# A change to a kernel

A Trainium2 kernel in raw Bass. Each change is traced through the code before it is run; then its result is given, and at the end why.

## The inputs

From the reference program:

~~~python
kernel_name = 'mk_adaln_d1_jaxref_r8_3e5533'
~~~

The reference program's inputs, by name, type and shape:

~~~text
L0_attn_x: float32 [2, 1024, 128]
L0_attn_Wq: float32 [256, 128]
L0_attn_Wk: float32 [256, 128]
L0_attn_Wv: float32 [1024, 128]
L0_attn_Wk_enc: float32 [256, 128]
L0_attn_Wv_enc: float32 [1024, 128]
L0_attn_Wout: float32 [128, 1024]
L0_ffn_W1: float32 [8, 128, 512]
L0_ffn_b1: float32 [8, 512]
L0_ffn_W2: float32 [8, 512, 128]
L0_ffn_b2: float32 [8, 128]
L0_ffn_Wr: float32 [128, 8]
L0_ffn_br: float32 [8]
L0_c: float32 [2, 128]
L0_wmod: float32 [128, 768]
~~~

## The kernel

This version passes the check below. Parts that the changes do not touch are left out, as marked.

~~~python
from contextlib import ExitStack
import concourse.bass as bass
from concourse import mybir
F32 = mybir.dt.float32
F16 = mybir.dt.float16
BF16 = mybir.dt.bfloat16
ACT = mybir.ActivationFunctionType
ALU = mybir.AluOpType
AX = mybir.AxisListType
P = 128
B, N, D = 2, 1024, 128
H, FD, HD = 16, 16, 64
ENC = 64
E, PF = 8, 512
PT = PF // P
TILES = B * N // P
BT = N // P
PAIRS = H // 2
NP = B * PAIRS
CH = 4
CT = TILES // CH
VW = 130
VROW = 2 * (BT + 1) * VW
# ... lines 24 to 27 left out
A_BUFS = 5
S_BUFS = 2
LAG = 4
PI = 4
def _units():
    first = lambda s: [(0, 512, s, 0, 0), (512, 384, s, 1, 128), (896, 128, s, 3, 384)]
    full = lambda s, j: [(0, 512, s, j, 512), (512, 512, s, j + 1, 512)]
    last = lambda s: [(0, 512, s, 4, 512), (512, 384, s, 5, 640), (896, 128, s, 7, 896)]
# ... lines 36 to 38 left out
UNITS = _units()
NU = len(UNITS)
# ... lines 41 to 44 left out
GROUPS = [(0, 0), (1, 0), (0, 1), (1, 1)]
def adaln_block(nc, x, wqkT, wvT, woT, w1, b1T, w2, b2, wr, br, cT, wmod, ident, half_count, index_order, out):
    ctx = ExitStack()
    with ctx:
        def sb(name, shape, dt):
            return ctx.enter_context(nc.sbuf_tensor(name, shape, dt))
        def sem(name):
            return ctx.enter_context(nc.semaphore(name))
        xs = sb("xs", [P, TILES, D], F32)
        hTf = sb("hTf", [P, TILES * P], F32)
# ... lines 55 to 58 left out
        WA = 3 * 256 + 3 * 1024
        wah = sb("wah", [P, WA], F16)
        wal = sb("wal", [P, WA], F16)
        Q0, K0, KE0, V0, VE0, O0 = 0, 256, 512, 768, 768 + 1024, 768 + 2048
        w1h = sb("w1h", [P, E, PF], F16)
        w1l = sb("w1l", [P, E, PF], F16)
        w2h = sb("w2h", [P, E, PT, D], F16)
        w2l = sb("w2l", [P, E, PT, D], F16)
        C = sb("C", [P, NP, BT, 2, HD + 1], F32)
        vst = sb("vst", [P, 2, PAIRS, 2 * VW], F16)
        id32 = sb("id32", [P, P], F32)
        arena = sb("arena", [P, 49152 // 4], F32)
        def view(byte, shape, dt):
            n = 1
            for s in shape:
                n *= s
            size = n * (4 if dt == F32 else 2)
            a = arena[:, byte // 4:(byte + size) // 4]
            if dt != F32:
                a = a.bitcast(dt)
            if len(shape) > 1:
                names = "abcd"[:len(shape)]
                a = a.rearrange(f"p ({' '.join(names)}) -> p {' '.join(names)}",
                                **{n_: s for n_, s in zip(names, shape)})
            return a
        xn = view(0, [TILES, D], F32)
# ... lines 85 to 91 stand in the diff
        SLOT = 2 * (N + 2 * N + P + VROW)
        SLOT0 = 49152 - 1024 - 2 * SLOT
        qS = [view(SLOT0 + SLOT * i, [N], F16) for i in range(2)]
# ... lines 95 to 102 stand in the diff
        Glo = [view(16384 + 4096 * i, [PT, 512], F16) for i in range(2)]
        acc = view(32768, [TILES, D], F32)
        kenc_sb = hTf[:, 0:N].bitcast(F16).rearrange("p (b c s g t) -> p b c s g t", b=B, c=2, s=2, g=2)
        kenc = [[[kenc_sb[:, b, part, s] for s in range(2)] for part in range(2)] for b in range(B)]
        vencst = sb("vencst", [P, B, PAIRS, VW], F16)
        stats = view(31744, [TILES, 6], F32)
        mv = sb("mv", [P, TILES, 2], F32)
        rs = sb("rs", [P, 4, TILES], F32)
        cs = sb("cs", [P, B], F32)
# ... lines 112 to 114 left out
        gate = sb("gate", [P, 4, P], F32)
        gtmp = view(8192 + WA * 4 + 6 * D * 4, [4, P], F32)
        hc = sb("hc", [P, BT], F32)
        sqb = sb("sqb", [P, 1], F32)
        zr = view(18432, [NP, BT, 2], F32)
# ... lines 120 to 134 left out
        ps = ctx.enter_context(nc.psum_tensor("ps", [P, 8, 512], F32))
        Sb = [ps[:, 2 * i:2 * i + 2, :].rearrange("p a b -> p (a b)") for i in range(2)]
        sQ = nc.dram_tensor("scratch_q", [B, P, PAIRS, N], F16, kind="Internal").ap()
        sK = nc.dram_tensor("scratch_k", [B, P, PAIRS, N], F16, kind="Internal").ap()
        sKE = nc.dram_tensor("scratch_k_enc", [B, P, PAIRS, P], F16, kind="Internal").ap()
        sV = nc.dram_tensor("scratch_v", [NP, P, VROW], F16, kind="Internal").ap()
        ld_c = sem("c_loaded"); ld_wm = sem("wmod_loaded"); ld_id = sem("identity_loaded"); ld_hc = sem("half_counts_loaded"); ld_x = [sem(f"x_loaded{q}") for q in range(CH)]; ld_wa = sem("attn_weights_loaded")
        ld_w1 = sem("w1_loaded"); ld_w2 = sem("w2_loaded"); ld_k = sem("consts_loaded"); ld_b2 = sem("b2_loaded")
        silu_done = sem("silu_done"); scb_done = sem("silu_broadcast")
        mod_ps = sem("mod_products"); mod_out = sem("modulation_banks_read")
        gate_step = sem("gate_step"); gate_done = sem("gate_done")
# ... lines 146 to 153 stand in the diff
        prj_free = sem("projection_bank_free")
        v_stored = [sem("v_stored_even"), sem("v_stored_odd")]; stacked = [sem("stacked_batch0"), sem("stacked_batch1")]
        enc_ps = sem("enc_products"); enc_hi = sem("enc_hi"); enc_lo = sem("enc_lo")
        slot = [sem("slot0_loaded"), sem("slot1_loaded")]
        s_ready = sem("scores_ready");
        sq_done = sem("squared"); mk_done = sem("masked"); lo_done = sem("a_lo_done"); lo_pool = sem("a_lo_done_by_pool")
# ... lines 160 to 166 stand in the diff
        up_ps = sem("up_products"); g_ok = sem("gelu_done"); glo = sem("gelu_lo"); up_free = sem("g_buffer_free")
        dn_ps = sem("down_products"); acc_done = sem("accumulated"); b2_ps = sem("b2_products"); b2_zeroed = sem("b2_blocks_zeroed"); b2_read = sem("b2_part_read")
        fin_done = sem("final_done"); out_done = sem("out_stored"); fstep = sem("final_step")
        prj_c = sem("running_sums_out"); count_done = sem("half_counts_in_C"); chain = sem("vector_chain"); z0 = sem("den_ready"); dn_free = sem("down_bank_free")
        def part_at(name, c, g):
            return plain[name][:, bass.ds(c // 2, 1), g, bass.ds((c % 2) * 512, 512)].rearrange("p a t -> p (a t)")
# ... lines 173 to 178 stand in the diff
            sp.dma_start(cs[:], cT).then_inc(ld_c, 16)
            sp.dma_start(hc[:], half_count).then_inc(ld_hc, 16)
            for q in range(4):
                sp.dma_start(xs[:, CT * q:CT * q + CT, :],
                             x[CT * q:CT * q + CT].rearrange("t p d -> p t d")).then_inc(ld_x[q], 16)
            sp.dma_start(wms, wmod).then_inc(ld_wm, 16)
            sp.dma_start(id32[:], ident).then_inc(ld_id, 16)
# ... lines 186 to 192 stand in the diff
            def store_v(t):
                sp.wait_ge(v_out, 2 * (t + 1) + 2)
                b, at = t // BT, 2 * VW * (t % BT)
                sp.dma_start(sV[PAIRS * b:PAIRS * (b + 1), :, at:at + 2 * VW].rearrange("n p v -> p n v"),
                             vst[:, t % 2]).then_inc(v_stored[t % 2], 16)
            def store_encoder_keys(b, s, r):
                to = sKE[b, 64 * s + 16 * r:64 * s + 16 * r + 16].rearrange("i (k g) t -> k i (g t)", g=2)
                sp.dma_start(to, kenc[b][r // 2][s][64 * s:64 * s + 64].rearrange("p g t -> p (g t)")).then_inc(enc_stored, 16)
            def store_encoder_values(b, s):
# ... lines 202 to 220 stand in the diff
                                       (kS[hf][:, 2 * N:], sKE, slice(0, P))):
                    at = src[bass.ds(n // PAIRS, 1), rows, bass.ds(n % PAIRS, 1), :]
                    sp.dma_start(dst, at.rearrange("a p n t -> (a p) (n t)")).then_inc(slot[hf], 16)
# ... lines 224 to 236 stand in the diff
            with sp.Fori(0, NP // 2 - 1) as it:
                for hf in range(2):
                    sp.wait_ge(av_done, it * (2 * NU) + (NU * (hf + 1) + A_BUFS))
                    load(it * 2 + (hf + 2), hf)
            sp.wait_ge(b2_zeroed, 1)
            for i in range(4):
                sp.dma_start(b2s[32 * i:32 * i + E, i, :], b2).then_inc(ld_b2, 16)
            with sp.Fori(0, CH) as c:
                sp.wait_ge(fin_done, c + 1)
                sp.dma_start(out[bass.ds(c * CT, CT)].rearrange("t p d -> p t d"), acc[:, bass.ds(c * CT, CT), :]).then_inc(out_done, 16)
            sp.wait_ge(out_done, 16 * CH)
        @block.gpsimd
        def _(gp):
            for hf in range(2):
                gp.memset(vst[:, hf].rearrange("p a (s v) -> p a s v", s=2)[:, :, :, HD:HD + 1], 1.0)
                gp.memset(vencst[:, hf, :, HD:HD + 1], 1.0)
                gp.memset(vencst[:, hf, :, VW - 1:VW], 0.0)
                gp.memset(vst[:, hf].rearrange("p a (s v) -> p a s v", s=2)[:, :, :, VW - 1:VW], 0.0)
# ... lines 255 to 261 stand in the diff
            def store_stack(b):
                for name, dst, rows in (("qh", sQ, (0, 2)), ("ql", sQ, (1, 3)), ("kh", sK, (0, 1)), ("kl", sK, (2, 3))):
                    for s in range(2):
                        for r in rows:
                            to = dst[b, 64 * s + 16 * r:64 * s + 16 * r + 16].rearrange("i (k g) t -> k i (g t)", g=2)
                            gp.dma_start(to, plain[name][64 * s:64 * s + 64, b].rearrange("p g t -> p (g t)"))\
                              .then_inc(stacked[b], 16)
            gp.wait_ge(scan_done, B)
# ... lines 270 to 284 stand in the diff
                gp.memset(vS[hf][64:P, 2 * VW * BT:2 * VW * BT + VW], 0.0)
                last = gp.memset(vS[hf][0:64, 2 * VW * BT + VW:VROW], 0.0)
            last.then_inc(slot_zeroed, 1)
            def tri(ap, blocks):
                return nc.gpsimd.affine_select(out=ap, in_=ap, compare_op=ALU.is_ge, fill=0.0, base=0,
                                               pattern=[[0, blocks], [1, P]], channel_multiplier=-1)
            def squared(it, k):
                gp.wait_ge(sq_done, it * IU + (k + 1))
                gp.sem_inc(pool_turn, 1)
            with gp.Fori(0, NP // PI) as it:
                for k in range(IU):
                    a = A32[k % A_BUFS]
                    kk = k % NU
                    if kk == 0:
                        squared(it, k)
                        gp.tensor_scalar(a, a, 1.0, 0.5, ALU.mult, ALU.add).then_inc(mk_done, 1)
                    elif kk == 3:
                        squared(it, k)
                        tri(a.rearrange("p (b c) -> p b c", b=4)[:, :, 0:P], 4).then_inc(mk_done, 1)
                    elif kk in POOL_LOW:
                        squared(it, k)
                        hi = a.bitcast(BF16).rearrange("p (n two) -> p n two", two=2)[:, :, 1]
                        gp.tensor_tensor(Alo[k % A_BUFS], a, hi, ALU.subtract).then_inc(lo_pool, 1)
                    elif kk in MASKED:
# ... lines 309 to 325 stand in the diff
            nc.scalar.activation(scT[:], cs[:], ACT.Silu).then_inc(silu_done, 1)
            def stddev(k):
                act.wait_ge(var_done, k)
                nc.scalar.activation(rs[:, 1, :], rs[:, 0, :], ACT.Sqrt).then_inc(std_done, 1)
            def hidden_hi(k):
                with act.Fori(0, CH) as c:
                    act.wait_ge(hTf_done, CH * k + c + 1)
                    nc.scalar.activation(hh[:, bass.ds(c * 512, 512)], hTf[:, bass.ds(c * 512, 512)], ACT.Copy).then_inc(hh_done, 1)
            stddev(1)
            act.wait_ge(ld_wa, 48)
            nc.scalar.activation(wah[:], wst, ACT.Copy).then_inc(wa_hi, 1)
# ... lines 337 to 341 left out
            for b in range(B):
                act.wait_ge(enc_ps, 2 * b + 1)
                for s in range(2):
                    nc.scalar.activation(kenc_sb[:, b, 0, s, :, 64 * s:64 * s + 64],
                                         ps[:, 4 + 2 * b, 0:128].rearrange("p (g t) -> p g t", g=2), ACT.Copy).then_inc(enc_hi, 1)
                act.wait_ge(enc_ps, 2 * b + 2)
                for s in range(2):
                    nc.scalar.activation(vencst[64 * s:64 * s + 64, b, :, 0:HD],
                                         ps[64 * s:64 * s + 64, 5 + 2 * b, :].rearrange("p (a e) -> p a e", e=HD), ACT.Copy).then_inc(enc_hi, 1)
            act.wait_ge(setup_done, 1)
            act.wait_ge(clo_done, B)
            act.wait_ge(count_done, 1)
            act.sem_inc(prj_c, 2)
            with act.Fori(0, CH) as c:
# ... lines 356 to 375 stand in the diff
                    act.wait_ge(s_ready, it * IU + (k + 1))
# ... lines 377 to 387 stand in the diff
            nc.scalar.activation(rk.rearrange("p t e -> p (t e)"), rk.rearrange("p t e -> p (t e)"), ACT.Exp).then_inc(exp_done, 1)
            nc.scalar.preload_act_table(ACT.Gelu_apprx_tanh)
            act.wait_ge(ld_k, 16 * 4)
            act.sem_inc(g_ok, PT)
            with act.Fori(0, CH) as c:
                for e in range(E):
                    act.wait_ge(dn_ps, c * E + (e + 1))
                    for pt in range(PT):
                        act.wait_ge(up_ps, c * (E * PT) + (e * PT + pt + 1))
                        nc.scalar.activation(G[e % 2][:, pt, :], ps[:, pt, :], ACT.Gelu_apprx_tanh,
                                             bias=b1s[:, e, pt:pt + 1]).then_inc(g_ok, 1)
        @block.vector
        def _(v):
            step = [0]
            def link(ins):
                step[0] += 1
# ... lines 404 to 412 stand in the diff
                if k == 0:
                    for t in range(TILES):
# ... lines 415 to 422 stand in the diff
                v.wait_ge(var_done, k + 1)
                v.wait_ge(std_done, k + 1)
                link(nc.vector.reciprocal(rs[:, 2, :], rs[:, 1, :]))
                link(nc.vector.tensor_tensor(rs[:, 3, :], rs[:, 2, :], rs[:, 2, :], ALU.mult))
                link(nc.vector.tensor_tensor(rs[:, 3, :], rs[:, 3, :], rs[:, 0, :], ALU.mult))
# ... lines 428 to 443 stand in the diff
                with v.Fori(0, CH) as c:
                    v.wait_ge(hh_done, CH * k + c + 1)
                    nc.vector.tensor_tensor(hl[:, bass.ds(c * 512, 512)], hTf[:, bass.ds(c * 512, 512)],
                                            hh[:, bass.ds(c * 512, 512)], ALU.subtract).then_inc(hl_done, 1)
            statistics(0)
            normalise(0, xn)
            v.wait_ge(mod_ps, 1)
            nc.vector.tensor_copy(modT[:].rearrange("p m b -> p (m b)"), ps[:, 6, 0:8])
            link(nc.vector.tensor_copy(gate[:].rearrange("p m d -> p (m d)"), ps[:, 7, :]))
            v.sem_inc(mod_out, 1)
            for m in (1, 3):
                last = nc.vector.tensor_scalar(modT[:, m, :], modT[:, m, :], 1.0, None, ALU.add)
# ... lines 456 to 472 left out
            for b in range(B):
                v.wait_ge(enc_hi, 4 * b + 2)
                for s in range(2):
                    last = nc.vector.tensor_tensor(kenc_sb[:, b, 1, s, :, 64 * s:64 * s + 64],
# ... lines 477 to 480 left out
                for s in range(2):
                    last = nc.vector.tensor_tensor(vencst[64 * s:64 * s + 64, b, :, HD + 1:2 * HD + 1],
# ... lines 483 to 486 left out
            with v.Fori(0, CH) as c:
                for u in range(4):
                    v.wait_ge(prj_hi, c * 4 + (u + 1))
                    hi = part_at(("qh", "kh")[u // 2], c, u % 2)
                    lo = part_at(("ql", "kl")[u // 2], c, u % 2)
# ... lines 492 to 501 left out
            def low(it, k):
# ... lines 503 to 510 left out
                hi = a.bitcast(BF16).rearrange("p (n two) -> p n two", two=2)[:, :, 1]
                nc.vector.tensor_tensor(Alo[k % A_BUFS], a, hi, ALU.subtract).then_inc(lo_done, 1)
            def evacuate(it, k):
                v.wait_ge(av_done, it * IU + (k + 1 + A_BUFS))
                for s, half in DONE_AFTER[k % NU]:
                    acc_c = C[:, bass.ds(it * PI + k // NU, 1), 4 * half:4 * half + 4, s, :].rearrange("p a t e -> p (a t) e")
                    y = ps[:, 4 + 2 * s + half, 0:4 * (HD + 1)].rearrange("p (t e) -> p t e", t=4)
                    nc.vector.tensor_tensor(acc_c, y, acc_c, ALU.add).then_inc(y_free, 1)
            v.sem_inc(y_free, 4)
            with v.Fori(0, NP // PI) as it:
                for k in range(IU):
                    low(it, k)
# ... lines 523 to 547 stand in the diff
            hidden_lo(1)
            v.wait_ge(ld_k, 16 * 4)
            v.wait_ge(sc_ps, CH)
            every = lambda ap: ap[:, :, None].to_broadcast([P, TILES, E])
            orders = order[:, None, :].to_broadcast([P, TILES, E])
            link(nc.vector.tensor_tensor(sco, ps[:, 6, 0:TILES * E].rearrange("p (t e) -> p t e", e=E),
                                         brs[:, None, :].to_broadcast([P, TILES, E]), ALU.add))
            def pick(scores, chosen, peak):
# ... lines 556 to 574 left out
            with v.Fori(0, CH) as c:
                def accumulate(e):
                    v.wait_ge(dn_ps, c * E + (e + 1) + 2)
                    v.wait_ge(dn_free, c * E + (e + 2))
                    for i in range(CT):
# ... lines 580 to 582 left out
                        if e == 0:
                            last = nc.vector.tensor_scalar(at, y, weight, None, ALU.mult)
                        else:
                            last = nc.vector.scalar_tensor_tensor(out=at, in0=y, scalar=weight, in1=at,
                                                                  op0=ALU.mult, op1=ALU.add)
                    last.then_inc(dn_free, 1)
                for e in range(E):
                    for j in range(2):
                        v.wait_ge(g_ok, c * (E * PT) + (e * PT + 2 * j + 2 + PT))
                        g = G[e % 2][:, 2 * j:2 * j + 2, :]
                        hi = g.bitcast(BF16).rearrange("p a (n two) -> p a n two", two=2)[:, :, :, 1]
# ... lines 594 to 604 left out
                row = gate[:, bass.ds(c // 2 + 2, 1), :].to_broadcast([P, CT, D])
# ... lines 606 to 608 left out
                nc.vector.tensor_tensor(at, at, row, ALU.mult).then_inc(fstep, 1)
                v.wait_ge(fstep, c + 1)
                nc.vector.tensor_tensor(at, at, xs[:, bass.ds(c * CT, CT), :], ALU.add).then_inc(fin_done, 1)
        @block.tensor
        def _(pe):
            mm = nc.tensor.matmul
            def three(dst, sh, sl, mh, ml):
                mm(dst, sh, mh, start=True, stop=False)
                mm(dst, sh, ml, start=False, stop=False)
                return mm(dst, sl, mh, start=False, stop=True)
            def router(c):
                pe.wait_ge(hTf_done, CH + c + 1)
                for t in range(CT * c, CT * (c + 1)):
                    last = mm(ps[:, 6, E * t:E * (t + 1)], hTf[:, P * t:P * (t + 1)], wrs[:], start=True, stop=True)
# ... lines 623 to 635 stand in the diff
            for m, col in enumerate((0, 1, 3, 4)):
                mm(ps[:, 6, 2 * m:2 * m + 2], wms[:, col * D:(col + 1) * D], scT[:], start=True, stop=True)
            pe.wait_ge(scb_done, 1)
            for m, col in enumerate((2, 5)):
                for b in range(B):
                    last = mm(ps[:, 7, (2 * m + b) * D:(2 * m + b + 1) * D], scb[:, b, :], wms[:, col * D:(col + 1) * D],
                              start=True, stop=True)
            last.then_inc(mod_ps, 1)
# ... lines 644 to 646 left out
            pe.wait_ge(hl_done, CH)
            pe.wait_ge(mod_out, 1)
            pe.wait_ge(hTf_done, CH)
            for b in range(B):
                t = slice(N * b, N * b + ENC)
                for g in range(2):
                    w = slice(KE0 + P * g, KE0 + P * (g + 1))
                    last = three(ps[:, 4 + 2 * b, ENC * g:ENC * (g + 1)], wah[:, w], wal[:, w], hh[:, t], hl[:, t])
                last.then_inc(enc_ps, 1)
                for s in range(2):
                    w = slice(VE0 + 512 * s, VE0 + 512 * (s + 1))
                    last = three(ps[64 * s:64 * s + 64, 5 + 2 * b, :], hh[:, t], hl[:, t], wah[:, w], wal[:, w])
# ... lines 659 to 679 left out
            def scores(it, k):
                hf, unit = (k // NU) % 2, UNITS[k % NU]
# ... lines 682 to 685 left out
                for off, w, s, j, q0 in unit:
                    col = 2 * N if j == "enc" else N * s + P * j
                    last = mm(Sb[k % S_BUFS][:, off:off + w], kS[hf][:, col:col + P], qS[hf][:, q0:q0 + w], start=True, stop=True)
                last.then_inc(s_ready, 1)
            def products(hf, k, blocks, first):
                a = A32[k % A_BUFS]
                hi = a.bitcast(BF16).rearrange("p (n two) -> p n two", two=2)[:, :, 1]
                for n, (off, s, j, i) in enumerate(blocks):
# ... lines 694 to 699 left out
                    last = mm(y, Alo[k % A_BUFS][:, off:off + P], vv[:, 0:HD + 1], **one)
                return last
            def weighted(it, k):
                j, hf, kk = k // NU, k // NU % 2, k % NU
# ... lines 704 to 708 left out
                if kk == 0:
                    for n, (s, half) in enumerate(GROUPS[:3]):
                        pe.wait_ge(y_free, it * (4 * PI) + (4 * j + n + 1))
                        products(hf, k, [(512 * half + P * m, s, "enc", 4 * half + m) for m in range(4)], True)
                    return
                blocks = [(off + P * m, s, key, q0 // P + m) for off, w, s, key, q0 in UNITS[kk] for m in range(w // P)]
                last = products(hf, k, blocks, False)
                if kk == 1:
                    s, half = GROUPS[3]
                    pe.wait_ge(y_free, it * (4 * PI) + (4 * j + 4))
# ... lines 719 to 724 stand in the diff
            with pe.Fori(0, NP // PI - 1) as it:
                for k in range(IU):
                    scores(it, k + LAG)
                    weighted(it, k)
            for k in range(IU):
                if k + LAG < IU:
                    scores(NP // PI - 1, k + LAG)
# ... lines 732 to 759 stand in the diff
            with pe.Fori(0, CH) as c:
                def up(e):
                    for pt in range(PT):
                        pe.wait_ge(g_ok, c * (E * PT) + (e * PT + pt + 1))
                        w = slice(P * pt, P * (pt + 1))
                        three(ps[:, pt, :], w1h[:, e, w], w1l[:, e, w], hh[:, bass.ds(c * 512, 512)],
                              hl[:, bass.ds(c * 512, 512)]).then_inc(up_ps, 1)
                def down(e):
                    pe.wait_ge(dn_free, c * E + (e + 1))
                    pe.wait_ge(glo, c * (2 * E) + (2 * e + 2))
                    hi = G[e % 2].bitcast(BF16).rearrange("p a (n two) -> p a n two", two=2)[:, :, :, 1]
                    for i in range(CT):
                        bank, t = ps[:, 4 + e % 2, i * D:(i + 1) * D], slice(P * i, P * (i + 1))
                        for pt in range(PT):
                            mm(bank, hi[:, pt, t], w2h[:, e, pt, :], start=pt == 0, stop=False)
                            mm(bank, hi[:, pt, t], w2l[:, e, pt, :], start=False, stop=False)
                            last = mm(bank, Glo[e % 2][:, pt, t], w2h[:, e, pt, :], start=False, stop=pt == PT - 1)
# ... lines 777 to 827 left out
~~~

## The check

Each version is built for the chip and then run in the instruction-level simulator with its race detector on. The run must end, and the outputs must be finite and agree with the reference within bounds. A version can fail by a data race, a semaphore race, a deadlock, NaN or inf, wrong values, a read of memory that it has not written, or a refusal by the build. The simulator fills memory that was never written with NaN and refuses most reads of bytes that still belong to an earlier tile. The race detector takes semaphore waits and drains, with what follows from them, as order. Queue order serves between TensorE's matmuls and transposes, except in the row-tile case below; on another engine it does not order a compute instruction's write after an earlier compute instruction's read, whatever the distance. It also counts as data races, when nothing orders them, two engines on one PSUM bank and 32-partition quadrant, reads included; two matmuls from different row tiles of one tiling mode into one bank and quadrant; and two Pool instructions in which different Q7 cores both read or both write the same 16 partitions, the cores being counted from each operand's start partition. A wait on an engine's compute instruction covers its earlier compute instructions. Most reads of SBUF or PSUM bytes last written under another tensor's name are refused, padding included.

## Change 1, to the kernel above

~~~diff
--- before.py
+++ after.py
@@ -85,7 +85,8 @@
         wst = view(8192, [WA], F32)
         wms = view(8192 + WA * 4, [6 * D], F32)
         cums = [view(4 * N * b, [N], F32) for b in range(B)]
-        ffs = view(32768, [E * PF], F32)
+        ffs1 = view(32768, [E * PF], F32)
+        ffs2 = C[:, PAIRS:NP].rearrange("p n t s e -> p (n t s e)")[:, 0:E * PF]
         plain = {n_: view(8192 * i, [B, 2, N], F16) for i, n_ in enumerate(("qh", "ql", "kh", "kl"))}
         A32 = [view(4096 * i, [1024], F32) for i in range(4)] + [ch[:].bitcast(F32)]
         Alo = [view(16384 + 2048 * i, [1024], F16) for i in range(4)] + [cl[:, 0:1024]]
@@ -95,8 +96,11 @@
         kS = [view(SLOT0 + SLOT * i + 2 * N, [2 * N + P], F16) for i in range(2)]
         vS = [view(SLOT0 + SLOT * i + 2 * (3 * N + P), [VROW], F16) for i in range(2)]
         an = [view(4096 * i, [H, HD], F32) for i in range(2)]
-        aTh = [view(8192 + 2048 * i, [PAIRS, P], F16) for i in range(2)]
+        anl = [view(20480 + 2048 * i, [H, HD], F16) for i in range(2)]
+        aTh = [view(8192 + 2048 * i, [PAIRS, P], BF16) for i in range(2)]
         aTl = [view(12288 + 2048 * i, [PAIRS, P], F16) for i in range(2)]
+        id16 = view(19456, [P], F16)
+        idb16 = view(19712, [P], BF16)
         tmp = [view(16384 + 512 * i, [D], F32) for i in range(2)]
         xn2 = view(24576, [TILES, D], F32)
         G = [view(8192 * i, [PT, 512], F32) for i in range(2)]
@@ -146,8 +150,8 @@
         wa_hi = sem("wa_hi"); wa_lo = sem("wa_lo"); ff_split = sem("ffn_split")
         setup_done = sem("setup_done"); kenc_zero = sem("kenc_zeroed"); pool_turn = sem("pool_turn"); enc_stored = sem("encoder_stored"); slot_zeroed = sem("slots_zeroed")
         st_done = sem("bn_stats_done"); agg_done = sem("bn_aggr_done")
-        var_done = sem("var_plus_eps"); std_done = sem("std_done"); rstd_step = sem("rstd_step")
-        xn_done = sem("xn_done"); tr_done = sem("transposed"); hTf_done = sem("hTf_done")
+        var_done = sem("var_plus_eps"); std_done = sem("std_done");
+        xn_done = sem("xn_done");  tr_done = sem("transposed"); hTf_done = sem("hTf_done")
         hh_done = sem("hh_done"); hl_done = sem("hl_done")
         scan_done = sem("scan_done"); chi_done = sem("cum_hi"); clo_done = sem("cum_lo")
         prj_ps = sem("projection_products"); prj_hi = sem("projection_hi"); prj_out = sem("projection_out"); v_ps = sem("v_products"); c_ps = sem("running_sum_products"); v_hi = sem("v_hi"); v_out = sem("v_out")
@@ -160,7 +164,7 @@
         av_done = sem("a_buffers_free_and_units_done")
         y_free = sem("y_bank_free")
         z_done = sem("z_done"); an_done = sem("normalized"); at_ps = sem("attn_transposed")
-        at_hi = sem("attnT_hi"); at_lo = sem("attnT_lo"); o_ps = sem("out_products"); g_done = sem("gated")
+        at_copied = sem("attnT_copied"); anl_done = sem("attn_lo_done"); o_ps = sem("out_products"); g_done = sem("gated")
         x1_done = sem("x1_done")
         sc_ps = sem("router_products"); rt = sem("router_step"); exp_done = sem("exp_done")
         w_ready = sem("expert_weights_ready"); wts_zeroed = sem("wts_zeroed"); wc_done = sem("chunk_weights_copied"); wt_ps = sem("weights_transposed"); wt_done = sem("wT_done")
@@ -173,6 +177,10 @@
         def sums_at(it, i, half):
             at = C[:, bass.ds((it // (BT // 2)) * PAIRS + 4 * half, 4), bass.ds((it % (BT // 2)) * 2 + i, 1), :, 0:HD]
             return at.rearrange("p n a s e -> p (n a) s e")
+        def half_counts(engine, n0, n1):
+            for n in range(n0, n1):
+                last = engine.tensor_copy(C[:, n, :, :, HD], hc[:, :, None].to_broadcast([P, BT, 2]))
+            return last
         block = ctx.enter_context(nc.Block())
         @block.sync
         def _(sp):
@@ -186,7 +194,8 @@
             sp.dma_start(wst[:, 0:V0], wqkT).then_inc(ld_wa, 16)
             sp.dma_start(wst[:, V0:O0], wvT).then_inc(ld_wa, 16)
             sp.dma_start(wst[:, O0:WA], woT).then_inc(ld_wa, 16)
-            sp.dma_start(ffs, w1).then_inc(ld_w1, 16)
+            sp.dma_start(ffs1, w1).then_inc(ld_w1, 16)
+            sp.dma_start(ffs2, w2).then_inc(ld_w2, 16)
             for dst, src in ((wrs[:], wr), (b1s[:], b1T), (order[:], index_order)):
                 sp.dma_start(dst, src).then_inc(ld_k, 16)
             sp.dma_start(brs[:], br.partition_broadcast(P)).then_inc(ld_k, 16)
@@ -202,19 +211,6 @@
                 rows, col = slice(64 * s, 64 * s + 64), VW * (2 * BT + s)
                 sp.dma_start(sV[PAIRS * b:PAIRS * (b + 1), rows, col:col + VW].rearrange("n p v -> p n v"),
                              vencst[rows, b]).then_inc(enc_stored, 16)
-            sp.sem_inc(v_stored[0], 16)
-            sp.sem_inc(v_stored[1], 16)
-            sp.wait_ge(enc_lo, 2 * B)
-            for t in range(TILES):
-                store_v(t)
-                if t == 6:
-                    sp.wait_ge(ff_split, 2)
-                    sp.dma_start(ffs, w2).then_inc(ld_w2, 16)
-                if t < BT:
-                    store_encoder_keys(t // 4, t % 2, t // 2 % 2)
-                    store_encoder_keys(t // 4, t % 2, t // 2 % 2 + 2)
-                elif t < BT + 4:
-                    store_encoder_values((t - BT) // 2, t % 2)
             def load(n, hf):
                 lo, hi, V2 = slice(0, 64), slice(64, P), 2 * VW * BT
                 for dst, src, rows in ((qS[hf], sQ, slice(0, P)), (kS[hf][lo, 0:N], sK, lo), (kS[hf][hi, N:2 * N], sK, hi),
@@ -224,13 +220,24 @@
                 for rows, c0, c1 in ((slice(0, P), 0, V2), (lo, V2, V2 + VW), (hi, V2 + VW, V2 + 2 * VW)):
                     sp.dma_start(vS[hf][rows, c0:c1], sV[bass.ds(n, 1), rows, c0:c1].rearrange("a p t -> (a p) t"))\
                       .then_inc(slot[hf], 16)
-            sp.wait_ge(enc_stored, 16 * B * (8 + 2))
-            sp.wait_ge(slot_zeroed, 1)
-            sp.wait_ge(stacked[0], 16 * 16)
-            for hf in range(2):
-                sp.wait_ge(v_stored[hf], 16 * (BT // 2 + 1))
-            load(0, 0)
-            load(1, 1)
+            sp.sem_inc(v_stored[0], 16)
+            sp.sem_inc(v_stored[1], 16)
+            sp.wait_ge(enc_lo, 2 * B)
+            for t in range(TILES):
+                if t == TILES - 2:
+                    sp.wait_ge(enc_stored, 16 * B * (8 + 2))
+                    sp.wait_ge(slot_zeroed, 1)
+                    sp.wait_ge(stacked[0], 16 * 16)
+                    for hf in range(2):
+                        sp.wait_ge(v_stored[hf], 16 * (BT // 2 + 1))
+                    load(0, 0)
+                    load(1, 1)
+                store_v(t)
+                if t < BT:
+                    store_encoder_keys(t // 4, t % 2, t // 2 % 2)
+                    store_encoder_keys(t // 4, t % 2, t // 2 % 2 + 2)
+                elif t < BT + 4:
+                    store_encoder_values((t - BT) // 2, t % 2)
             sp.wait_ge(stacked[1], 16 * 16)
             for hf in range(2):
                 sp.wait_ge(v_stored[hf], 16 * (TILES // 2 + 1))
@@ -255,7 +262,7 @@
             gp.memset(sqb[:], SQ_BIAS).then_inc(setup_done, 1)
             gp.wait_ge(wa_hi, 1)
             gp.tensor_tensor(wal[:], wst, wah[:], ALU.subtract).then_inc(wa_lo, 1)
-            def split(hi, lo, n):
+            def split(ffs, hi, lo, n):
                 gp.tensor_scalar(hi, ffs, 1.0, 0.0, ALU.mult, ALU.add).then_inc(ff_split, 1)
                 gp.wait_ge(ff_split, 2 * n + 1)
                 gp.tensor_tensor(lo, ffs, hi, ALU.subtract).then_inc(ff_split, 1)
@@ -270,15 +277,17 @@
             gp.wait_ge(hl_done, CH)
             gp.memset(hTf[:, 0:N], 0.0).then_inc(kenc_zero, 1)
             gp.wait_ge(ld_w1, 16)
-            split(w1h[:].rearrange("p e f -> p (e f)"), w1l[:].rearrange("p e f -> p (e f)"), 0)
+            split(ffs1, w1h[:].rearrange("p e f -> p (e f)"), w1l[:].rearrange("p e f -> p (e f)"), 0)
+            gp.wait_ge(ld_w2, 16)
+            split(ffs2, w2h[:].rearrange("p e a d -> p (e a d)"), w2l[:].rearrange("p e a d -> p (e a d)"), 1)
+            gp.wait_ge(ff_split, 4)
+            half_counts(gp, PAIRS, NP).then_inc(count_done, 1)
             for b in range(B):
                 gp.wait_ge(prj_out, 8 * (b + 1))
                 store_stack(b)
-            gp.wait_ge(ld_w2, 16)
-            split(w2h[:].rearrange("p e a d -> p (e a d)"), w2l[:].rearrange("p e a d -> p (e a d)"), 1)
             for b in range(B):
                 gp.wait_ge(stacked[b], 16 * 16)
-            gp.wait_ge(ff_split, 4)
+            gp.wait_ge(count_done, 2)
             for hf in range(2):
                 gp.memset(kS[hf][64:P, 0:N], 0.0)
                 gp.memset(kS[hf][0:64, N:2 * N], 0.0)
@@ -309,17 +318,22 @@
                         squared(it, k)
                         tri(a.rearrange("p (b c) -> p b c", b=2)[:, :, 0:P], 2)
                         tri(a[:, 896:1024].rearrange("p (b c) -> p b c", b=1), 1).then_inc(mk_done, 1)
+            def normalise_heads(t, b):
+                src = C[:, PAIRS * b:PAIRS * (b + 1), bass.ds(t, 1), :, 0:HD].rearrange("p n a s e -> p (n a) s e")
+                zz = zr[:, PAIRS * b:PAIRS * (b + 1), bass.ds(t, 1), :].rearrange("p n a s -> p (n a) s")[:, :, :, None]\
+                    .to_broadcast([P, PAIRS, 2, HD])
+                gp.tensor_tensor(an[b].rearrange("p (n s) e -> p n s e", s=2), src, zz, ALU.mult).then_inc(an_done, 1)
             gp.wait_ge(z_done, 1)
+            for b in range(B):
+                normalise_heads(0, b)
+            gp.wait_ge(z_done, 2)
             gp.memset(b2s, 0.0).then_inc(b2_zeroed, 1)
             gp.memset(wts, 0.0).then_inc(wts_zeroed, 1)
-            with gp.Fori(0, BT) as t:
+            with gp.Fori(1, BT) as t:
                 for b in range(B):
-                    src = C[:, PAIRS * b:PAIRS * (b + 1), bass.ds(t, 1), :, 0:HD].rearrange("p n a s e -> p (n a) s e")
-                    zz = zr[:, PAIRS * b:PAIRS * (b + 1), bass.ds(t, 1), :].rearrange("p n a s -> p (n a) s")[:, :, :, None]\
-                        .to_broadcast([P, PAIRS, 2, HD])
                     gp.wait_ge(at_ps, t * 2 + (b + 1))
                     gp.sem_inc(pool_turn, 1)
-                    gp.tensor_tensor(an[b].rearrange("p (n s) e -> p n s e", s=2), src, zz, ALU.mult).then_inc(an_done, 1)
+                    normalise_heads(t, b)
         @block.scalar
         def _(act):
             act.wait_ge(ld_c, 16)
@@ -356,20 +370,23 @@
                 for u in range(4):
                     act.wait_ge(prj_ps, c * 4 + (u + 1))
                     nc.scalar.activation(part_at(("qh", "kh")[u // 2], c, u % 2), ps[:, u, :], ACT.Copy).then_inc(prj_hi, 1)
-            with act.Fori(0, TILES // 2) as it:
-                for i in range(2):
-                    for half in range(2):
-                        act.wait_ge(v_ps, it * 4 + (2 * i + half + 1))
-                        if half == 0:
-                            act.wait_ge(v_stored[i], it * 16 + 16)
-                        dst = vst[:, i, 4 * half:4 * half + 4].rearrange("p a (s v) -> p a s v", s=2)[:, :, :, 0:HD]
-                        nc.scalar.activation(dst, ps[:, half, :].rearrange("p (a s e) -> p a s e", a=4, s=2),
-                                             ACT.Copy).then_inc(v_hi, 1)
-                    for half in range(2):
-                        act.wait_ge(c_ps, it * 4 + (2 * i + half + 1))
-                        nc.scalar.activation(sums_at(it, i, half),
-                                             ps[:, 2 + half, :].rearrange("p (a s e) -> p a s e", a=4, s=2),
-                                             ACT.Copy).then_inc(prj_c, 1)
+            for batch in range(B):
+                if batch:
+                    act.wait_ge(count_done, 2)
+                with act.Fori(BT // 2 * batch, BT // 2 * (batch + 1)) as it:
+                    for i in range(2):
+                        for half in range(2):
+                            act.wait_ge(v_ps, it * 4 + (2 * i + half + 1))
+                            if half == 0:
+                                act.wait_ge(v_stored[i], it * 16 + 16)
+                            dst = vst[:, i, 4 * half:4 * half + 4].rearrange("p a (s v) -> p a s v", s=2)[:, :, :, 0:HD]
+                            nc.scalar.activation(dst, ps[:, half, :].rearrange("p (a s e) -> p a s e", a=4, s=2),
+                                                 ACT.Copy).then_inc(v_hi, 1)
+                        for half in range(2):
+                            act.wait_ge(c_ps, it * 4 + (2 * i + half + 1))
+                            nc.scalar.activation(sums_at(it, i, half),
+                                                 ps[:, 2 + half, :].rearrange("p (a s e) -> p a s e", a=4, s=2),
+                                                 ACT.Copy).then_inc(prj_c, 1)
             nc.scalar.preload_act_table(ACT.Square)
             with act.Fori(0, NP // PI) as it:
                 for k in range(IU):
@@ -377,11 +394,14 @@
                     act.wait_ge(av_done, it * IU + (k + 1))
                     nc.scalar.activation(A32[k % A_BUFS], Sb[k % S_BUFS], ACT.Square, bias=sqb[:, 0:1],
                                          scale=SQ_SCALE).then_inc(sq_done, 1)
+            act.sem_inc(at_copied, 2)
             with act.Fori(0, BT) as t:
                 for b in range(B):
                     act.wait_ge(at_ps, t * 2 + (b + 1) + 2)
                     act.wait_ge(o_ps, t * 2 + (b + 1))
-                    nc.scalar.activation(aTh[b].rearrange("p a t -> p (a t)"), Sb[b], ACT.Copy).then_inc(at_hi, 1)
+                    nc.scalar.activation(aTh[b].rearrange("p a t -> p (a t)"), ps[:, 2 * b, :].bitcast(BF16), ACT.Copy)
+                    nc.scalar.activation(aTl[b].rearrange("p a t -> p (a t)"), ps[:, 2 * b + 1, :].bitcast(F16), ACT.Copy)\
+                      .then_inc(at_copied, 1)
             stddev(2)
             hidden_hi(1)
             act.wait_ge(rt, 1)
@@ -404,9 +424,7 @@
                 ins.then_inc(chain, 1)
                 v.wait_ge(chain, step[0])
             v.wait_ge(ld_hc, 16)
-            for n in range(NP):
-                last = nc.vector.tensor_copy(C[:, n, :, :, HD], hc[:, :, None].to_broadcast([P, BT, 2]))
-            last.then_inc(count_done, 1)
+            half_counts(nc.vector, 0, PAIRS).then_inc(count_done, 1)
             v.wait_ge(silu_done, 1)
             nc.vector.tensor_copy(scb, scT[:, :, None].to_broadcast([P, B, P])).then_inc(scb_done, 1)
             def statistics(k):
@@ -415,8 +433,9 @@
                         if t % CT == 0:
                             v.wait_ge(ld_x[t // CT], 16)
                         nc.vector.bn_stats(stats[:, t, :], xs[:, t, :]).then_inc(st_done, 1)
-                for t in range(TILES):
-                    v.wait_ge(st_done, TILES * k + t + 1)
+                for n in range(TILES):
+                    t = n if k == 0 else BT * (n % 2) + n // 2
+                    v.wait_ge(st_done, TILES * k + n + 1)
                     nc.vector.bn_aggr(mv[:, t, :], stats[:, t, :]).then_inc(agg_done, 1)
                 v.wait_ge(agg_done, TILES * (k + 1))
                 nc.vector.tensor_scalar(rs[:, 0, :], mv[:, :, 1], LN_EPS, None, ALU.add).then_inc(var_done, 1)
@@ -428,16 +447,16 @@
                 link(nc.vector.tensor_scalar(rs[:, 3, :], rs[:, 3, :], -0.5, 1.5, ALU.mult, ALU.add))
                 link(nc.vector.tensor_tensor(rs[:, 2, :], rs[:, 2, :], rs[:, 3, :], ALU.mult))
             def normalise(k, dst):
-                for t in range(TILES):
-                    last = nc.vector.tensor_scalar(dst[:, t, :], xs[:, t, :], mv[:, t, 0:1], rs[:, 2, t:t + 1],
-                                                   ALU.subtract, ALU.mult)
-                    if t % CT == CT - 1:
-                        last.then_inc(xn_done, 1)
+                for c in range(CH):
+                    for t in range(CT * c, CT * (c + 1)):
+                        last = nc.vector.tensor_scalar(dst[:, t, :], xs[:, t, :], mv[:, t, 0:1], rs[:, 2, t:t + 1],
+                                                       ALU.subtract, ALU.mult)
+                    last.then_inc(xn_done, 1)
             def modulate(k):
                 for c in range(CH):
                     v.wait_ge(tr_done, CH * k + c + 1)
                     b = c // 2
-                    nc.vector.tensor_scalar(hTf[:, 512 * c:512 * c + 512], ps[:, 4 + c % 2, :],
+                    nc.vector.tensor_scalar(hTf[:, 512 * c:512 * c + 512], ps[:, 2 + c, :],
                                             modT[:, 2 * k + 1, b:b + 1], modT[:, 2 * k, b:b + 1],
                                             ALU.mult, ALU.add).then_inc(hTf_done, 1)
             def hidden_lo(k):
@@ -523,25 +542,44 @@
                     if k >= 2 and (k - 2) % NU in DONE_AFTER:
                         evacuate(it, k - 2)
                 evacuate(it, IU - 1)
-            v.sem_inc(at_lo, 2)
             v.sem_inc(g_done, 2)
             v.wait_ge(y_free, 4 * NP + 4)
             nc.vector.tensor_scalar(zr[:], C[:, :, :, :, HD], EPS, None, ALU.add).then_inc(z0, 1)
             v.wait_ge(z0, 1)
-            nc.vector.reciprocal(zr[:], zr[:]).then_inc(z_done, 1)
-            with v.Fori(0, BT) as t:
+            nc.vector.reciprocal(zr[:, :, 0:1], zr[:, :, 0:1]).then_inc(z_done, 1)
+            nc.vector.reciprocal(zr[:, :, 1:BT], zr[:, :, 1:BT]).then_inc(z_done, 1)
+            def attention_low(t, b):
+                v.wait_ge(an_done, t * 2 + (b + 1))
+                v.wait_ge(at_ps, t * 2 + (b + 1))
+                hi = an[b].bitcast(BF16).rearrange("p h (e two) -> p h e two", two=2)[:, :, :, 1]
+                nc.vector.tensor_tensor(anl[b], an[b], hi, ALU.subtract).then_inc(anl_done, 1)
+            def row(t, b):
+                return xs[:, bass.ds(t + BT * b, 1), :].rearrange("p a d -> p (a d)")
+            def gated(t, b):
+                v.wait_ge(o_ps, t * 2 + (b + 1) + 2)
+                nc.vector.tensor_tensor(tmp[b], ps[:, 4 + b, 0:D], gate[:, b, :], ALU.mult).then_inc(g_done, 1)
+            def residual(t, b):
+                v.wait_ge(g_done, t * 2 + (b + 1) + 2)
+                nc.vector.tensor_tensor(row(t, b), row(t, b), tmp[b], ALU.add).then_inc(x1_done, 1)
+            def row_statistics(t, b):
+                v.wait_ge(x1_done, t * 2 + (b + 1))
+                nc.vector.bn_stats(stats[:, bass.ds(t + BT * b, 1), :].rearrange("p a d -> p (a d)"), row(t, b)).then_inc(st_done, 1)
+            nc.vector.tensor_copy(id16, id32[:])
+            nc.vector.tensor_copy(idb16, id32[:])
+            for b in range(B):
+                attention_low(0, b)
+            with v.Fori(0, BT - 1) as t:
+                attention_low(t + 1, 0)
+                gated(t, 0)
+                attention_low(t + 1, 1)
+                residual(t, 0)
+                gated(t, 1)
+                row_statistics(t, 0)
+                residual(t, 1)
+                row_statistics(t, 1)
+            for step_of in (gated, residual, row_statistics):
                 for b in range(B):
-                    v.wait_ge(at_hi, t * 2 + (b + 1))
-                    nc.vector.tensor_tensor(aTl[b].rearrange("p a t -> p (a t)"), Sb[b], aTh[b].rearrange("p a t -> p (a t)"),
-                                            ALU.subtract).then_inc(at_lo, 1)
-                for b in range(B):
-                    xt = xs[:, bass.ds(t + BT * b, 1), :].rearrange("p a d -> p (a d)")
-                    v.wait_ge(o_ps, t * 2 + (b + 1) + 2)
-                    nc.vector.tensor_tensor(tmp[b], ps[:, 4 + b, 0:D], gate[:, b, :], ALU.mult).then_inc(g_done, 1)
-                    v.wait_ge(g_done, t * 2 + (b + 1) + 2)
-                    nc.vector.tensor_tensor(xt, xt, tmp[b], ALU.add).then_inc(x1_done, 1)
-                    v.wait_ge(x1_done, t * 2 + (b + 1))
-                    nc.vector.bn_stats(stats[:, bass.ds(t + BT * b, 1), :].rearrange("p a d -> p (a d)"), xt).then_inc(st_done, 1)
+                    step_of(BT - 1, b)
             statistics(1)
             normalise(1, xn2)
             modulate(1)
@@ -623,13 +661,9 @@
                 last.then_inc(sc_ps, 1)
             def transposes(k, src):
                 for c in range(CH):
-                    if k == 1 and c >= 2:
-                        router(c - 2)
                     pe.wait_ge(xn_done, CH * k + c + 1)
-                    if c >= 2:
-                        pe.wait_ge(hTf_done, CH * k + c - 1)
                     for i in range(CT):
-                        last = nc.tensor.transpose(ps[:, 4 + c % 2, i * P:(i + 1) * P], src[:, CT * c + i, :], id32[:])
+                        last = nc.tensor.transpose(ps[:, 2 + c, i * P:(i + 1) * P], src[:, CT * c + i, :], id32[:])
                     last.then_inc(tr_done, 1)
             pe.wait_ge(ld_wm, 16)
             pe.wait_ge(silu_done, 1)
@@ -719,6 +753,7 @@
                     last = products(hf, k - 1, [(512 * half + P * m, s, "enc", 4 * half + m) for m in range(4)], True)
                 last.then_inc(av_done, 2 if kk == 1 else 1)
             pe.wait_ge(prj_c, 2 * TILES + 2)
+            pe.wait_ge(v_out, 2 * TILES + 2)
             pe.sem_inc(av_done, A_BUFS)
             for k in range(LAG):
                 scores(0, k)
@@ -732,28 +767,38 @@
                 weighted(NP // PI - 1, k)
             pe.sem_inc(at_ps, 2)
             pe.sem_inc(o_ps, 2)
-            with pe.Fori(0, BT) as t:
-                for b in range(B):
-                    pe.wait_ge(an_done, t * 2 + (b + 1))
-                    pe.wait_ge(at_lo, t * 2 + (b + 1))
-                    for p in range(PAIRS):
-                        last = nc.tensor.transpose(Sb[b][:, P * p:P * (p + 1)],
-                                                   an[b][:, 2 * p:2 * p + 2, :].rearrange("p s e -> p (s e)"), id32[:])
-                    last.then_inc(at_ps, 1)
-                for b in range(B):
-                    pe.wait_ge(at_lo, t * 2 + (b + 1) + 2)
-                    pe.wait_ge(g_done, t * 2 + (b + 1))
-                    bank = ps[:, 4 + b, 0:D]
-                    for p in range(PAIRS):
-                        w = slice(O0 + D * p, O0 + D * (p + 1))
-                        mm(bank, aTh[b][:, p, :], wah[:, w], start=p == 0, stop=False)
-                        mm(bank, aTh[b][:, p, :], wal[:, w], start=False, stop=False)
-                        last = mm(bank, aTl[b][:, p, :], wah[:, w], start=False, stop=p == PAIRS - 1)
-                    last.then_inc(o_ps, 1)
+            def transpose_heads(t, b):
+                pe.wait_ge(anl_done, t * 2 + (b + 1))
+                pe.wait_ge(at_copied, t * 2 + (b + 1))
+                hi = an[b].bitcast(BF16).rearrange("p h (e two) -> p h e two", two=2)[:, :, :, 1]
+                for p in range(PAIRS):
+                    for src, ident16, bank, dt in ((hi, idb16, 2 * b, BF16), (anl[b], id16, 2 * b + 1, F16)):
+                        last = nc.tensor.transpose(ps[:, bank, :].bitcast(dt)[:, P * p:P * (p + 1)],
+                                                   src[:, 2 * p:2 * p + 2].rearrange("p s e -> p (s e)"), ident16)
+                last.then_inc(at_ps, 1)
+            def project(t, b):
+                pe.wait_ge(at_copied, t * 2 + (b + 1) + 2)
+                pe.wait_ge(g_done, t * 2 + (b + 1))
+                bank = ps[:, 4 + b, 0:D]
+                for p in range(PAIRS):
+                    w = slice(O0 + D * p, O0 + D * (p + 1))
+                    mm(bank, aTh[b][:, p, :], wah[:, w], start=p == 0, stop=False)
+                    mm(bank, aTh[b][:, p, :], wal[:, w], start=False, stop=False)
+                    last = mm(bank, aTl[b][:, p, :], wah[:, w], start=False, stop=p == PAIRS - 1)
+                last.then_inc(o_ps, 1)
+            transpose_heads(0, 0)
+            with pe.Fori(0, BT - 1) as t:
+                transpose_heads(t, 1)
+                project(t, 0)
+                transpose_heads(t + 1, 0)
+                project(t, 1)
+            transpose_heads(BT - 1, 1)
+            project(BT - 1, 0)
+            project(BT - 1, 1)
             pe.wait_ge(ld_k, 16 * 4)
             transposes(1, xn2)
-            router(2)
-            router(3)
+            for c in range(CH):
+                router(c)
             pe.wait_ge(ff_split, 4)
             pe.wait_ge(ld_b2, 16 * 4)
             pe.sem_inc(dn_ps, 2)
~~~

### Trace

1. Hunks in order.
- `ffs` splits into `ffs1` (arena 32768) and `ffs2` (a view of `C[:, 8:16]`).
- New arena views `anl`, `id16`, `idb16`; `aTh` becomes BF16.
- `rstd_step`, `at_hi`, `at_lo` go; `at_copied`, `anl_done` arrive.
- `half_counts` helper; SP loads `w2` into `ffs2` at the start.
- `load(0,0)` and `load(1,1)` move inside the `store_v` loop, at t = 14.
- Pool splits both weights early, fills counts for pairs 8..15, and waits `count_done` 2.
- Pool `normalise_heads(0, b)` is peeled after `z_done` 1.
- The ACT v loop splits per batch; ACT copies banks 2b, 2b+1 into `aTh`, `aTl`.
- Vector counts only pairs 0..7; the `bn_aggr` order changes; `modulate` reads bank 2+c; the tail is pipelined.
- PE transposes go to bank 2+c and lose the `hTf_done` wait and interleaved routers; a `v_out` wait is added; 16-bit head transposes.

2. `ffs2`. Pairs 8..15 of `C` hold 8·8·2·65 = 8320 floats per partition and 4096 are used, so it fits. The DMA is the first writer, under the name `C`. Vector no longer writes the half counts of those pairs. Pool reads after `ld_w2`, then `gp.wait_ge(ff_split, 4)` precedes `half_counts(gp, PAIRS, NP)`. ACT writes batch-1 sums after `act.wait_ge(count_done, 2)`. All ordered.

3. `count_done`. It now has two incrementers: Vector, near its start, and Pool. The unchanged ACT line `act.wait_ge(count_done, 1)` could be met by either. Is Pool's increment ordered after Vector's? Pool passes `scan_done` and `gp.wait_ge(hl_done, CH)` first. `hl_done` comes from Vector's `hidden_lo`, which is issued after the Vector counts, and a wait on an engine's compute instruction covers its earlier compute instructions. Value 1 is always Vector's. The same holds for `z_done` 1 and 2, both raised by Vector in order.

4. The early loads: what bytes do they write? VROW = 2·9·130 = 2340. SLOT = 2·(1024+2048+128+2340) = 11080. SLOT0 = 49152−1024−22160 = 25968. The slots cover 25968..48128, overlapping `plain["kl"]` (24576..32768), `stats` and `ffs1` (32768..49152). `slot_zeroed` follows Pool's waits on both `stacked[b]` and on `count_done` 2, which itself follows `ff_split` 4. The loads therefore come after the last readers of `kl` and `ffs1`. They read batch 0 of `sV`: `v_stored[hf]` ≥ 80 is the pre-increment plus four stores.

5. Is 80 met only by those four stores? At t = 14, SP has issued stores 0..13, seven per semaphore. Each `store_v(t)` waits on `v_out`, which follows ACT's `v_hi`, and ACT waits `v_stored[i] >= it*16+16`, the completion of store t−2. So each store of a parity is issued after the previous one completes, and 80 is unambiguous.

6. Deadlock at t = 14? `slot_zeroed` needs `prj_out` 16 and the Pool DMAs, none of which needs stores 14 or 15. ACT's batch-1 wait needs Pool's splits, which need `ld_w1`, `ld_w2`, `hl_done`. ACT's last trip (it = 7) needs `v_stored` 128, reached by stores 12 and 13, already issued. No cycle appears.

7. Removed dependence: the loads used to imply `v_out` 34 before the scores. PE now has `pe.wait_ge(v_out, 2 * TILES + 2)`, so banks 0 and 1 are read out before `scores` writes `Sb[0]`. `A32[4]` and `Alo[4]` alias `ch` and `cl`, and `prj_c` 34 covers the PE sums that read them. Stores 14 and 15 read `vst` and write batch 1 of `sV`, guarded by the later `v_stored` 144 wait.

8. Transposes into banks 2..5, k = 0. Each chunk owns a bank, so the `hTf_done` wait is unneeded. The encoder products into banks 4..7 follow `pe.wait_ge(hTf_done, CH)`. For k = 1, banks 2 and 3 were last read by ACT at `at_copied` 18, awaited in `project(7, 1)`. Banks 4 and 5 were last read by `gated`, earlier on Vector than `xn_done` 5. The routers write bank 6 after `hTf_done`.

9. New bytes in the tail. `an` 0..8192, `aTh` 8192..12288, `aTl` 12288..16384, `tmp` 16384..17408, `zr` 18432..19456, `id16` 19456..19712, `idb16` 19712..19968, `anl` 20480..24576. They are disjoint. `id16` and `anl` overlie `Alo[1..3]`, whose readers end before `y_free` 68, awaited on Vector first. PE reads the identities after `anl_done` 1, a later Vector instruction. `id32` was loaded before the k = 0 transposes that Vector's `modulate(0)` awaited. The offsets of `b2s` and `wts` stand in lines left out.

10. Tail counters. `at_ps`, `o_ps`, `at_copied` and `g_done` start at 2.
- `transpose_heads(0,0)` needs `anl_done` 1 and `at_copied` 1, and raises `at_ps` to 3.
- ACT (0,0) waits 3 and raises `at_copied` to 3.
- `transpose_heads(0,1)` gives 4; `project(0,0)` waits `at_copied` 3 and gives `o_ps` 3.
- `transpose_heads(1,0)` needs `anl_done` 3. `attention_low(1,0)` needs `an_done` 3 and `at_ps` 3; Pool (1,0) needs `at_ps` 3. All are available.
- `attention_low(1,1)` needs `at_ps` 4, issued earlier. `gated(0,1)` needs `o_ps` 4, and `project(0,1)` needs only `at_copied` 4 and `g_done` 2.
- Middle, t = 3: `project(3,0)` needs `g_done` 7, from `gated(2,0)`; `transpose_heads(4,0)` needs `at_copied` 9, from copy (3,0).
- Last: `at_ps`, `at_copied`, `o_ps`, `g_done` end at 18 and `anl_done` at 16.
The order is consistent with no cycle.

11. Write-after-read in the tail. Pool rewrites `an[b]` after `at_ps` of (t−1, b), which follows `anl_done`, Vector's read. `anl[b]` is rewritten after the same `at_ps`. ACT rewrites `aTh`/`aTl` after `o_ps` t·2+b+1, which is `project(t−1, b)`. `tmp[b]`: `residual(t,b)` is awaited through `x1_done` in `row_statistics(t,b)` before `gated(t+1,b)`. Peeled `normalise_heads(0,b)` lost the `at_ps` 1 and 2 waits. It writes over `A32[0..1]`, but `z_done` 1 follows `y_free` 68 and so the last `av_done`. The first head transposes write banks 0..3 after the last squares, which the final `weighted` depends on. The first reciprocal follows the `z0` wait, and the second is behind that same wait.

12. `statistics(1)`. `st_done` arrives in the order (0,0), (0,1), (1,0) and so on. n maps to tile 8·(n%2)+n//2, so n = 1 is tile 8 and n = 15 is tile 15, which matches.

13. Legality and values. The Trainium skill, PSUM — Partial Sum Buffer, states that transposes write the input dtype uncast, and that 2-byte outputs land correctly with unit step and even, aligned runs. Each run here is 128 elements at byte 256·p, and 1024 elements fill one bank. ACT may read 2-byte PSUM. The source `hi[:, 2p:2p+2]` has strides 128 and 2 with 64 elements, so `(s e)` merges. A BF16 `aTh` against F16 `wah` mirrors `mm(bank, hi[...], w2h...)`; both are 2-byte SBUF operands. The high part is the truncated upper half and `anl` holds the remainder in F16. The dropped `aTl`·`wal` term is of order 2^-7·2^-11 relative, which is small.

14. Weighing. No certain fault was found. The riskiest new access is the early `load` over `kl` and `ffs1`, closed by `sp.wait_ge(slot_zeroed, 1)`. Next come the two-writer `count_done`, closed through `hl_done`, and builder acceptance of the strided 16-bit transposes. A pass is the likeliest result, with a residual chance of a race.

Verdict before the run: it passes the check (chance of passing: 66 in 100).

### Result

The version passed the check.

## Why change 1 passed

A near version failed with a data race:

~~~text
PsumBankConflict: PSUM bank conflict (core 0): PE WRITE(ps) and the earlier DVE READ(ps) both use PSUM bank 0, partitions 0-31, and nothing orders them: the earlier instruction is DVE instruction #130 and engine PE is only synchronized with DVE instructions through #129.
Prior Instruction I-1553 : DVE TensorTensor wait:S[v_hi]>=R[DVE_tmp_1550] out=[dt.float16@vst_set+2145:[[4160, 128], [130, 8], [1, 64]]] in=[dt.float32@ps_set:[[4096, 128], [1, 512]], dt.float16@vst_set+2080:[[4160, 128], [130, 8], [1, 64]]] op=AluOpType.subtract  update:S[v_out]++1
[cut]
~~~

From that version to this one (the hunks that bear on the fault; 5 others are left out):

~~~diff
--- before.py
+++ after.py
@@ -764,4 +754,5 @@
                 last.then_inc(av_done, 2 if kk == 1 else 1)
             pe.wait_ge(prj_c, 2 * TILES + 2)
+            pe.wait_ge(v_out, 2 * TILES + 2)
             pe.sem_inc(av_done, A_BUFS)
             for k in range(LAG):
~~~

The weakest place was the handover of PSUM banks 0 and 1 from the v projection to the first scores. The change moves `load(0, 0)` and `load(1, 1)` to t = 14. In the old order they came after `store_v(15)`, whose wait `2 * (t + 1) + 2` = 34 on `v_out` covered Vector's last read of those banks. The slot loads carried that order to the scores, likely through a `slot` wait in lines left out. At t = 14 SP has waited only for 2·14+2 = 30.

The remaining `pe.wait_ge(prj_c, 2 * TILES + 2)` counts ACT's copies, not Vector's. The added `pe.wait_ge(v_out, 2 * TILES + 2)` restores the order before `scores(0, 0)` writes `Sb[0]`, which is banks 0 and 1.

The near version lacks that line. Its message shows a PE write against a DVE read of bank 0, partitions 0-31. The reader I-1553 writes `vst` and raises `v_out`. PE was synchronized through #129, one short of #130. The PE instruction is cut off and is likely the first scores matmul.

The rule comes from the message, and the Trainium skill, PSUM — Partial Sum Buffer, agrees: two engines on one bank and quadrant at the same time raise a collision error and can read wrong data. Behaviour on the chip: not run.

The trace in hindsight. Step 7 decided it: it saw that the moved loads no longer implied `v_out` 34 and closed the gap with `pe.wait_ge(v_out, 2 * TILES + 2)`. Step 7 rested on Vector's `v_out` lines and the waits in `scores`, both left out; I-1553 in the near version's message confirms that Vector reads bank 0 and raises `v_out`. Steps 3, 5 and 6 leaned on unprinted Vector lines, step 9 left `b2s` and `wts` open, and step 14 left builder acceptance open. The pass settles these for the build and the simulator: the strided 16-bit transposes build, and the two-writer `count_done` raised no race.

To carry over. When a DMA is moved earlier on its queue, list the waits it used to stand behind and the engines that inherited them through its completion semaphore. For each PSUM bank reused afterwards, check that the writer is ordered after the last read of every engine that reads it, directly or through another engine's waits, not only of one.
